# A change to a kernel

A Trainium2 kernel in Tile for eight cores. Each change is traced through the code before it is run; then its result is given, and at the end why.

## The inputs

From the reference program:

~~~python
kernel_name = 'mk_recurrent_d1_jaxref_r8_d548a4'
~~~

The reference program's inputs, by name, type and shape, before any split over the cores:

~~~text
L0_attn_X: bfloat16 [4, 1024, 128]
L0_attn_Wq: bfloat16 [128, 1024]
L0_attn_Wk: bfloat16 [128, 1024]
L0_attn_Wv: bfloat16 [128, 1024]
L0_attn_Wpost: bfloat16 [1024, 128]
L0_ffn_weight: bfloat16 [128, 128]
L0_ffn_bias: bfloat16 [128]
~~~

## The kernel

This version passes the check below.

~~~python
from concourse import mybir
import concourse.bass as bass
from concourse.masks import make_identity
from concourse.libnrt import PhysicalAddress, TRN2_NUM_CORES_PER_NODE as NODE
from concourse.kernels.custom_comms.operand import DstId, remote_transfer
from concourse.kernels.custom_comms.subchip_allgather import get_dma_mask_from_physical, logical_to_physical_core_id
F32 = mybir.dt.float32
BF = mybir.dt.bfloat16
F16 = mybir.dt.float16
I32 = mybir.dt.int32
AF = mybir.ActivationFunctionType
ALU = mybir.AluOpType
AX = mybir.AxisListType
ET = mybir.EngineType
SHIFT = 64.0
NB = 8
NCH = 8 * NB
def input_shard_spec():
    return {"L0_attn_X": (("core_a", "core_b"), "hbm", None)}
def kernel(tc, ins, outs):
    nc = tc.nc
    out = outs[0]
    X = ins["L0_attn_X"]
    with (
        tc.sbuf_pool(name="c", bufs=1) as cp,
        tc.sbuf_pool(name="pp", bufs=12) as pp,
        tc.sbuf_pool(name="wk", bufs=2) as wp,
        tc.psum_pool(name="s", bufs=3) as sp,
        tc.psum_pool(name="a", bufs=2) as ap_,
        tc.manual_schedule(engines={ET.PE, ET.Activation, ET.DVE, ET.Pool, ET.SP}),
    ):
        x = cp.tile([128, 4, 128], BF, name="x")
        nc.sync.dma_start(out=x[:], in_=X[0, :, :].rearrange("(p t) d -> p t d", t=4))
        Wk = cp.tile([128, 1024], BF, name="Wk")
        Wq = cp.tile([128, 1024], BF, name="Wq")
        Wv = cp.tile([128, 1024], BF, name="Wv")
        Wp = cp.tile([128, NB, 128], BF, name="Wp")
        Wf = cp.tile([128, 128], BF, name="Wf")
        bz = cp.tile([128, 128], BF, name="bz")
        oh = cp.tile([128, 128], BF, name="oh")
        nc.scalar.dma_start(out=Wk[:, 0:256], in_=ins["L0_attn_Wk"][:, 0:256])
        nc.sync.dma_start(out=Wq[:, 0:256], in_=ins["L0_attn_Wq"][:, 0:256])
        nc.scalar.dma_start(out=Wv[:, 0:256], in_=ins["L0_attn_Wv"][:, 0:256])
        nc.sync.dma_start(out=Wk[:, 256:1024], in_=ins["L0_attn_Wk"][:, 256:1024])
        nc.sync.dma_start(out=Wq[:, 256:1024], in_=ins["L0_attn_Wq"][:, 256:1024])
        nc.sync.dma_start(out=Wv[:, 256:1024], in_=ins["L0_attn_Wv"][:, 256:1024])
        nc.sync.dma_start(out=Wf[:], in_=ins["L0_ffn_weight"][:, :])
        nc.sync.dma_start(out=Wp[:], in_=ins["L0_attn_Wpost"][:, :].rearrange("(k p) o -> p k o", p=128))
        warm = cp.tile([128, 512], BF, name="warm")
        nc.vector.memset(warm[:], 0.0)
        eps = cp.tile([128, 1], F32, name="eps")
        nc.vector.memset(eps[:], 1e-5)
        jk = cp.tile([128, 1], F32, name="jk")
        idt = cp.tile([128, 128], F16, name="idt")
        make_identity(nc, idt[:])
        V = [cp.tile([128, 4, 4, 66], F16, name=f"V{g}") for g in range(4)]
        Vo = [cp.tile([128, 4, 4, 66], F16, name=f"Vo{g}") for g in range(4)]
        K_ = [cp.tile([128, 512], F16, name=f"K{p}") for p in range(NB)]
        Q_ = [cp.tile([128, 512], F16, name=f"Q{p}") for p in range(NB)]
        Ko = [cp.tile([128, 512], F16, name=f"Ko{p}") for p in range(NB)]
        for g in range(4):
            nc.gpsimd.memset(V[g][:, :, :, 64:66], 1.0)
        Wm = ap_.tile([128, 512], F32, name="A")
        def dummy(n, w=512):
            for _ in range(n):
                nc.tensor.matmul(Wm[:, 0:w], lhsT=warm[:, 0:128], rhs=warm[:, 0:w], start=True, stop=True)
        dummy(10)
        shared = [t[:] for t in Ko] + [t[:] for t in Vo]
        cc_cm = tc.collective(replica_groups=[list(range(8))], shared_outs=shared, sems=12)
        cc = cc_cm.__enter__()
        def exchange(k, src, dst):
            for arm in tc.SwitchCoreId([ET.Pool], n=NODE):
                pa = PhysicalAddress(arm.pa.node_id, arm.pa.rid, arm.pa.pnc ^ 1)
                cc.remote_dma_fused([remote_transfer(
                    dst_ids=[DstId(rid=pa.rid, pnc=pa.pnc)],
                    dma_engine_mask=get_dma_mask_from_physical(arm.pa.phys, pa.phys),
                    remote_sem=cc.sems[k].sem, src=src, dst=dst)])
            cc.wait_inc(cc.sems[k], 16, acquire=[dst])
        st = cp.tile([128, 4, 6], F32, name="st")
        mv = cp.tile([128, 4, 2], F32, name="mv")
        rs = cp.tile([128, 4], F32, name="rs")
        xn = cp.tile([128, 4, 128], F16, name="xn")
        xnT = cp.tile([128, 512], F16, name="xnT")
        for t in range(4):
            nc.vector.bn_stats(out=st[:, t, :], in_=x[:, t, :])
        for t in range(4):
            nc.vector.bn_aggr(out=mv[:, t, :], in_=st[:, t, :])
        nc.scalar.activation(rs[:], mv[:, :, 1], AF.Sqrt, bias=eps[:])
        nc.scalar.activation(jk[:], eps[:], AF.Exp)
        nc.vector.reciprocal(rs[:], rs[:])
        T0 = sp.tile([128, 4, 128], F16, name="S")
        for t in range(4):
            nc.vector.tensor_scalar(out=xn[:, t, :], in0=x[:, t, :], scalar1=mv[:, t, 0:1],
                                    scalar2=rs[:, t : t + 1], op0=ALU.subtract, op1=ALU.mult)
            nc.tensor.transpose(T0[:, t, :], xn[:, t, :], idt[:])
        dummy(2)
        nc.vector.tensor_copy(out=xnT[:], in_=T0[:].rearrange("p t d -> p (t d)"))
        AT = cp.tile([128, NB, 512], F16, name="AT")
        R = cp.tile([128, NB, 2, 4], F32, name="R")
        st_ = {}
        def projKQ(p, first=False):
            S = sp.tile([128, 2, 512], F32, name="S")
            for i, W in enumerate((Wk, Wq)):
                nc.tensor.matmul(S[:, i, :], lhsT=W[:, p * 128 : p * 128 + 128], rhs=xnT[:], start=True, stop=True)
            if first:
                dummy(3)
            nc.vector.tensor_copy(out=K_[p][:], in_=S[:, 0, :])
            if first:
                nc.scalar.copy(Q_[p][:], S[:, 1, :])
            else:
                nc.vector.tensor_copy(out=Q_[p][:], in_=S[:, 1, :])
            exchange(p, K_[p][:], Ko[p][:])
        def projV(S, g, half):
            for i in range(2):
                kt = 2 * half + i
                nc.tensor.matmul(S[:, i * 256 : i * 256 + 256], lhsT=xnT[:, kt * 128 : kt * 128 + 128],
                                 rhs=Wv[:, g * 256 : g * 256 + 256], start=True, stop=True)
        def evacV(S, g, half):
            Sv = S.rearrange("p (k h e) -> p k h e", k=2, e=64)
            nc.vector.tensor_copy(out=V[g][:, 2 * half : 2 * half + 2, :, 0:64], in_=Sv)
            if half == 1:
                exchange(8 + g, V[g][:], Vo[g][:])
        def scores(i):
            p, kt = divmod(i, 8)
            S = sp.tile([128, 1024], F32, name="S")
            for h in range(2):
                hs = slice(64 * h, 64 * h + 64)
                ks = slice((kt % 4) * 128, (kt % 4) * 128 + 128)
                K = (K_ if kt < 4 else Ko)[p][hs, ks]
                nc.tensor.matmul(S[:, h * 512 : h * 512 + 512], lhsT=K, rhs=Q_[p][hs, :], start=True, stop=True)
            P = pp.tile([128, 1024], BF, name="P")
            nc.scalar.activation(P[:], S[:], AF.Exp, bias=-SHIFT, scale=0.125)
            st_[i] = P
        def av(i):
            p, kt = divmod(i, 8)
            if kt == 0:
                st_[("A", p)] = [ap_.tile([128, 512], F32, name="A") for _ in range(2)]
            A = st_[("A", p)]
            P = st_.pop(i)
            Vt = (V if kt < 4 else Vo)[p // 2]
            for h in range(2):
                for q in range(4):
                    o = h * 512 + q * 128
                    nc.tensor.matmul(A[h][:, q * 65 : q * 65 + 65], lhsT=P[:, o : o + 128],
                                     rhs=Vt[:, kt % 4, (2 * p + h) % 4, 0:65], start=(kt == 0 and q == 0),
                                     stop=kt == 7, skip_group_check=True)
            if kt == 7:
                norm(p)
        def norm(p):
            A = st_.pop(("A", p))
            An = wp.tile([128, 4, 128], F16, name="An")
            for h in range(2):
                Av = A[h][:, 0:260].rearrange("p (q e) -> p q e", e=65)
                nc.vector.reciprocal(R[:, p, h, :], Av[:, :, 64])
                nc.vector.tensor_tensor(out=An[:, :, 64 * h : 64 * h + 64], in0=Av[:, :, 0:64],
                                        in1=R[:, p, h, :].unsqueeze(2).to_broadcast([128, 4, 64]), op=ALU.mult)
            st_[("An", p)] = An
        def trans(T, p):
            An = st_.pop(("An", p))
            for t in range(4):
                nc.tensor.transpose(T[:, t * 128 : t * 128 + 128], An[:, t, :], idt[:])
        xf = cp.tile([128, 4, 128], F32, name="xf")
        nm = cp.tile([128, 4], F32, name="nm")
        g2 = cp.tile([128, 512], F32, name="g2")
        xg = cp.tile([128, 512], F32, name="xg")
        xd = cp.tile([128, 4, 128], F16, name="xd")
        wd = cp.tile([128, 128], F16, name="wd")
        xdT = cp.tile([128, 5, 128], F16, name="xdT")
        every = [cp.tile([128, 8, 256], BF, name=f"every{j}") for j in range(2)]
        def ffn_x():
            nc.gpsimd.tensor_scalar(out=nm[:], in0=mv[:, :, 0], scalar1=-1.0, scalar2=1.0, op0=ALU.mult, op1=ALU.mult)
            for t in range(4):
                nc.gpsimd.tensor_scalar(out=xf[:, t, :], in0=x[:, t, :], scalar1=nm[:, t : t + 1],
                                        scalar2=rs[:, t : t + 1], op0=ALU.add, op1=ALU.mult)
            nc.gpsimd.memset(bz[:], 0.0)
            nc.gpsimd.memset(oh[:], 0.0)
            nc.gpsimd.memset(oh[0:1, :], 1.0)
            nc.sync.dma_start(out=bz[0:1, :], in_=ins["L0_ffn_bias"][None, :])
        def clear():
            for j in range(2):
                nc.gpsimd.memset(every[j][:], 0.0)
        def quant(src, nb, dst, tag):
            mx = cp.tile([128, nb], F32, name="mx" + tag)
            sc = cp.tile([128, nb], F32, name="sc" + tag)
            rc = cp.tile([128, nb], F32, name="rc" + tag)
            y = cp.tile([128, nb, 32], F32, name="y" + tag)
            m = cp.tile([128, nb, 32], F32, name="m" + tag)
            z = cp.tile([128, nb, 32], F32, name="z" + tag)
            bc = lambda t: t[:].unsqueeze(2).to_broadcast([128, nb, 32])
            def q0():
                nc.vector.tensor_reduce(out=mx[:], in_=src, axis=AX.X, op=ALU.max, apply_absolute_value=True)
                nc.vector.tensor_scalar(out=sc[:], in0=mx[:], scalar1=1.0 / 7.5, scalar2=1e-30, op0=ALU.mult, op1=ALU.max)
                nc.vector.reciprocal(rc[:], sc[:])
                nc.gpsimd.tensor_tensor(out=y[:], in0=src, in1=bc(rc), op=ALU.mult)
            def q1():
                nc.vector.tensor_scalar(out=m[:].bitcast(I32), in0=y[:].bitcast(I32), scalar1=0x7F800000, scalar2=None,
                                        op0=ALU.bitwise_and)
                nc.vector.tensor_scalar(out=m[:], in0=m[:], scalar1=1.0, scalar2=1.5 * 2.0**20, op0=ALU.max, op1=ALU.mult)
                nc.vector.scalar_tensor_tensor(out=z[:], in0=y[:], scalar=-1e-6, in1=m[:], op0=ALU.add, op1=ALU.add)
                nc.gpsimd.tensor_tensor(out=z[:], in0=z[:], in1=m[:], op=ALU.subtract)
                nc.gpsimd.tensor_tensor(out=dst, in0=z[:], in1=bc(sc), op=ALU.mult)
            return q0, q1
        wq0, wq1 = quant(Wf[:].rearrange("p (b k) -> p b k", k=32), 4, wd[:].rearrange("p (b k) -> p b k", k=32), "w")
        xq0, xq1 = quant(xf[:].rearrange("p t (b k) -> p (t b) k", k=32), 16, xd[:].rearrange("p t (b k) -> p (t b) k", k=32), "x")
        def ffn_t():
            T = sp.tile([128, 5, 128], F16, name="S")
            for t in range(4):
                nc.tensor.transpose(T[:, t, :], xd[:, t, :], idt[:])
            nc.tensor.transpose(T[:, 4, :], wd[:], idt[:])
            nc.vector.tensor_copy(out=xdT[:], in_=T[:])
        def ffn_m():
            H = sp.tile([128, 4, 128], F32, name="S")
            for t in range(4):
                nc.tensor.matmul(H[:, t, :], lhsT=xdT[:, t, :], rhs=xdT[:, 4, :], start=t == 0, stop=False, skip_group_check=True)
                nc.tensor.matmul(H[:, t, :], lhsT=oh[:], rhs=bz[:], start=False, stop=True, skip_group_check=True)
            Hf = H[:].rearrange("p t d -> p (t d)")
            th = cp.tile([128, 512], F32, name="th")
            nc.scalar.activation(th[:], Hf, AF.Tanh, scale=0.5)
            nc.vector.scalar_tensor_tensor(out=g2[:], in0=th[:], scalar=1.0, in1=Hf, op0=ALU.add, op1=ALU.mult)
            fl = lambda t: t[:].rearrange("p t d -> p (t d)")
            nc.gpsimd.tensor_scalar(out=xf[:], in0=xf[:], scalar1=0.5, scalar2=1.0, op0=ALU.mult, op1=ALU.mult)
            nc.gpsimd.tensor_tensor(out=xg[:], in0=fl(xf), in1=g2[:], op=ALU.mult)
            nc.gpsimd.tensor_tensor(out=xg[:], in0=xg[:], in1=fl(x), op=ALU.add)
        projKQ(0, first=True)
        nxt = {"s": 0, "a": 0}
        def do_s():
            scores(nxt["s"])
            nxt["s"] += 1
        def do_a(lag):
            if nxt["a"] < nxt["s"] - lag:
                av(nxt["a"])
                nxt["a"] += 1
        def slotK(b):
            if b + 1 < NB:
                projKQ(b + 1)
            else:
                ffn_m()
        def slotT(b):
            S = sp.tile([128, 1024], F32, name="S")
            T = S[:, 0:256].bitcast(F16)
            if b > 0:
                trans(T, b - 1)
            if b < 6:
                projV(S[:, 512:1024], 1 + b // 2, b % 2)
            if b > 0:
                nc.vector.tensor_copy(out=AT[:, b - 1, :], in_=T)
            if b < 6:
                evacV(S[:, 512:1024], 1 + b // 2, b % 2)
            elif b == 6:
                ffn_t()
        extra = {(1, 0): wq0, (1, 3): wq1, (1, 8): clear, (2, 0): xq0, (2, 8): xq1}
        PAT = "asssaaKaasassaTass"
        for b in range(NB):
            n = 0
            for ch in PAT:
                if ch == "s":
                    do_s()
                    if b == 0 and n == 0:
                        S = sp.tile([128, 1024], F32, name="S")
                        projV(S[:, 0:512], 0, 0)
                        projV(S[:, 512:1024], 0, 1)
                        evacV(S[:, 0:512], 0, 0)
                        evacV(S[:, 512:1024], 0, 1)
                        ffn_x()
                    n += 1
                elif ch == "a":
                    do_a(4 if b < NB - 1 else 3)
                elif ch == "K":
                    slotK(b)
                elif ch == "T":
                    slotT(b)
                f = extra.pop((b, n), None)
                if f:
                    f()
        cc_cm.__exit__(None, None, None)
        cc2_cm = tc.collective(replica_groups=[list(range(8))], shared_outs=[e[:] for e in every], sems=2, stream="gather")
        cc2 = cc2_cm.__enter__()
        while nxt["a"] < NCH:
            do_a(0)
        S = sp.tile([128, 1024], F32, name="S")
        T = S[:, 0:256].bitcast(F16)
        trans(T, NB - 1)
        nc.vector.tensor_copy(out=AT[:, NB - 1, :], in_=T)
        G = cp.tile([128, NB, 512], F16, name="G")
        res = [cp.tile([128, 256], BF, name=f"res{j}") for j in range(2)]
        for j in range(2):
            sl = slice(j * 256, j * 256 + 256)
            O = sp.tile([128, 256], F32, name="S")
            nc.scalar.activation(G[:, 0 : NB - 1, sl], AT[:, 0 : NB - 1, sl], AF.Gelu)
            nc.scalar.activation(G[:, NB - 1, sl], AT[:, NB - 1, sl], AF.Gelu)
            for p in range(NB):
                for t in range(2):
                    nc.tensor.matmul(O[:, t * 128 : t * 128 + 128], lhsT=G[:, p, (2 * j + t) * 128 : (2 * j + t) * 128 + 128],
                                     rhs=Wp[:, p, :], start=(p == 0 and t == 0), stop=p == NB - 1, skip_group_check=True)
            tmp = cp.tile([128, 256], F32, name=f"tmp{j}")
            nc.vector.scalar_tensor_tensor(out=tmp[:], in0=O[:], scalar=0.5, in1=g2[:, sl], op0=ALU.mult, op1=ALU.mult)
            nc.vector.tensor_tensor(out=res[j][:], in0=tmp[:], in1=xg[:, sl], op=ALU.add)
        for arm in tc.SwitchCoreId([ET.Pool], n=4 * NODE):
            r = arm.logical % 8
            dst = logical_to_physical_core_id((arm.logical - r) % NODE, arm.node_id_4, trn_type="TRN2")
            pa = PhysicalAddress.from_phys(dst)
            for j in range(2):
                cc2.remote_dma_fused([remote_transfer(
                    dst_ids=[DstId(rid=pa.rid, pnc=pa.pnc)],
                    dma_engine_mask=get_dma_mask_from_physical(arm.pa.phys, dst),
                    remote_sem=cc2.sems[j].sem, src=res[j][:], dst=every[j][:, r, :])])
            if r == 0:
                tot = 0
                for q in range(8):
                    src = logical_to_physical_core_id((arm.logical + q) % NODE, arm.node_id_4, trn_type="TRN2")
                    tot += bin(get_dma_mask_from_physical(src, dst)).count("1")
                for j in range(2):
                    cc2.wait_inc(cc2.sems[j], tot, acquire=[every[j][:]])
        cc2_cm.__exit__(None, None, None)
        ov = out[:, :, :].rearrange("b (h p t) d -> p b h (t d)", h=2, t=4)
        for j in range(2):
            nc.sync.dma_start(out=ov[:, :, :, j * 256 : j * 256 + 256], in_=every[j][:].rearrange("p (b h) f -> p b h f", h=2))
~~~

## The check

Each version is built for the chip and then run in the instruction-level simulator with its race detector on. The run must end, and the outputs must be finite and agree with the reference within bounds. A version can fail by a data race, a semaphore race, a deadlock, NaN or inf, wrong values, a read of memory that it has not written, or a refusal by the build. The simulator fills memory that was never written with NaN and refuses most reads of bytes that still belong to an earlier tile. Tile gives a tile its slot at its first write; tiles of one tag take their slots in the order in which the code first writes them, while other ready work may be reordered; a deadlock over slots is found when the kernel is built.

## Change 1, to the kernel above

~~~diff
--- before.py
+++ after.py
@@ -26,7 +26,7 @@
         tc.sbuf_pool(name="pp", bufs=12) as pp,
         tc.sbuf_pool(name="wk", bufs=2) as wp,
         tc.psum_pool(name="s", bufs=3) as sp,
-        tc.psum_pool(name="a", bufs=2) as ap_,
+        tc.psum_pool(name="a", bufs=1) as ap_,
         tc.manual_schedule(engines={ET.PE, ET.Activation, ET.DVE, ET.Pool, ET.SP}),
     ):
         x = cp.tile([128, 4, 128], BF, name="x")
@@ -60,10 +60,10 @@
         Ko = [cp.tile([128, 512], F16, name=f"Ko{p}") for p in range(NB)]
         for g in range(4):
             nc.gpsimd.memset(V[g][:, :, :, 64:66], 1.0)
-        Wm = ap_.tile([128, 512], F32, name="A")
+        Wm = ap_.tile([128, 2, 512], F32, name="A")
         def dummy(n, w=512):
             for _ in range(n):
-                nc.tensor.matmul(Wm[:, 0:w], lhsT=warm[:, 0:128], rhs=warm[:, 0:w], start=True, stop=True)
+                nc.tensor.matmul(Wm[:, 0, 0:w], lhsT=warm[:, 0:128], rhs=warm[:, 0:w], start=True, stop=True)
         dummy(10)
         shared = [t[:] for t in Ko] + [t[:] for t in Vo]
         cc_cm = tc.collective(replica_groups=[list(range(8))], shared_outs=shared, sems=12)
@@ -99,16 +99,20 @@
         R = cp.tile([128, NB, 2, 4], F32, name="R")
         st_ = {}
         def projKQ(p, first=False):
-            S = sp.tile([128, 2, 512], F32, name="S")
-            for i, W in enumerate((Wk, Wq)):
-                nc.tensor.matmul(S[:, i, :], lhsT=W[:, p * 128 : p * 128 + 128], rhs=xnT[:], start=True, stop=True)
+            if first:
+                SK = sp.tile([128, 512], F32, name="S")[:]
+                SQ = sp.tile([128, 512], F32, name="S")[:]
+            else:
+                S = sp.tile([128, 2, 512], F32, name="S")
+                SK, SQ = S[:, 0, :], S[:, 1, :]
+            nc.tensor.matmul(SK, lhsT=Wk[:, p * 128 : p * 128 + 128], rhs=xnT[:], start=True, stop=True)
+            nc.tensor.matmul(SQ, lhsT=Wq[:, p * 128 : p * 128 + 128], rhs=xnT[:], start=True, stop=True)
+            nc.vector.tensor_copy(out=K_[p][:], in_=SK)
             if first:
                 dummy(3)
-            nc.vector.tensor_copy(out=K_[p][:], in_=S[:, 0, :])
-            if first:
-                nc.scalar.copy(Q_[p][:], S[:, 1, :])
+                nc.scalar.copy(Q_[p][:], SQ)
             else:
-                nc.vector.tensor_copy(out=Q_[p][:], in_=S[:, 1, :])
+                nc.vector.tensor_copy(out=Q_[p][:], in_=SQ)
             exchange(p, K_[p][:], Ko[p][:])
         def projV(S, g, half):
             for i in range(2):
@@ -134,14 +138,14 @@
         def av(i):
             p, kt = divmod(i, 8)
             if kt == 0:
-                st_[("A", p)] = [ap_.tile([128, 512], F32, name="A") for _ in range(2)]
+                st_[("A", p)] = ap_.tile([128, 2, 512], F32, name="A")
             A = st_[("A", p)]
             P = st_.pop(i)
             Vt = (V if kt < 4 else Vo)[p // 2]
             for h in range(2):
                 for q in range(4):
                     o = h * 512 + q * 128
-                    nc.tensor.matmul(A[h][:, q * 65 : q * 65 + 65], lhsT=P[:, o : o + 128],
+                    nc.tensor.matmul(A[:, h, q * 65 : q * 65 + 65], lhsT=P[:, o : o + 128],
                                      rhs=Vt[:, kt % 4, (2 * p + h) % 4, 0:65], start=(kt == 0 and q == 0),
                                      stop=kt == 7, skip_group_check=True)
             if kt == 7:
@@ -149,11 +153,10 @@
         def norm(p):
             A = st_.pop(("A", p))
             An = wp.tile([128, 4, 128], F16, name="An")
-            for h in range(2):
-                Av = A[h][:, 0:260].rearrange("p (q e) -> p q e", e=65)
-                nc.vector.reciprocal(R[:, p, h, :], Av[:, :, 64])
-                nc.vector.tensor_tensor(out=An[:, :, 64 * h : 64 * h + 64], in0=Av[:, :, 0:64],
-                                        in1=R[:, p, h, :].unsqueeze(2).to_broadcast([128, 4, 64]), op=ALU.mult)
+            Av = A[:, :, 0:260].rearrange("p h (q e) -> p h q e", e=65)
+            nc.vector.reciprocal(R[:, p], Av[:, :, :, 64])
+            nc.vector.tensor_tensor(out=An[:].rearrange("p q (h e) -> p h q e", h=2), in0=Av[:, :, :, 0:64],
+                                    in1=R[:, p].unsqueeze(3).to_broadcast([128, 2, 4, 64]), op=ALU.mult)
             st_[("An", p)] = An
         def trans(T, p):
             An = st_.pop(("An", p))
@@ -162,7 +165,7 @@
         xf = cp.tile([128, 4, 128], F32, name="xf")
         nm = cp.tile([128, 4], F32, name="nm")
         g2 = cp.tile([128, 512], F32, name="g2")
-        xg = cp.tile([128, 512], F32, name="xg")
+        xg = cp.tile([128, 512], F16, name="xg")
         xd = cp.tile([128, 4, 128], F16, name="xd")
         wd = cp.tile([128, 128], F16, name="wd")
         xdT = cp.tile([128, 5, 128], F16, name="xdT")
@@ -219,8 +222,8 @@
             nc.vector.scalar_tensor_tensor(out=g2[:], in0=th[:], scalar=1.0, in1=Hf, op0=ALU.add, op1=ALU.mult)
             fl = lambda t: t[:].rearrange("p t d -> p (t d)")
             nc.gpsimd.tensor_scalar(out=xf[:], in0=xf[:], scalar1=0.5, scalar2=1.0, op0=ALU.mult, op1=ALU.mult)
-            nc.gpsimd.tensor_tensor(out=xg[:], in0=fl(xf), in1=g2[:], op=ALU.mult)
-            nc.gpsimd.tensor_tensor(out=xg[:], in0=xg[:], in1=fl(x), op=ALU.add)
+            nc.gpsimd.tensor_tensor(out=xf[:], in0=xf[:], in1=g2[:].rearrange("p (t d) -> p t d", t=4), op=ALU.mult)
+            nc.gpsimd.tensor_tensor(out=xg[:], in0=fl(xf), in1=fl(x), op=ALU.add)
         projKQ(0, first=True)
         nxt = {"s": 0, "a": 0}
         def do_s():
@@ -249,7 +252,7 @@
             elif b == 6:
                 ffn_t()
         extra = {(1, 0): wq0, (1, 3): wq1, (1, 8): clear, (2, 0): xq0, (2, 8): xq1}
-        PAT = "asssaaKaasassaTass"
+        PAT = "aasssaaKasasssaaTs"
         for b in range(NB):
             n = 0
             for ch in PAT:
@@ -283,16 +286,19 @@
         nc.vector.tensor_copy(out=AT[:, NB - 1, :], in_=T)
         G = cp.tile([128, NB, 512], F16, name="G")
         res = [cp.tile([128, 256], BF, name=f"res{j}") for j in range(2)]
+        dummy(4)
         for j in range(2):
             sl = slice(j * 256, j * 256 + 256)
             O = sp.tile([128, 256], F32, name="S")
-            nc.scalar.activation(G[:, 0 : NB - 1, sl], AT[:, 0 : NB - 1, sl], AF.Gelu)
-            nc.scalar.activation(G[:, NB - 1, sl], AT[:, NB - 1, sl], AF.Gelu)
-            for p in range(NB):
-                for t in range(2):
-                    nc.tensor.matmul(O[:, t * 128 : t * 128 + 128], lhsT=G[:, p, (2 * j + t) * 128 : (2 * j + t) * 128 + 128],
-                                     rhs=Wp[:, p, :], start=(p == 0 and t == 0), stop=p == NB - 1, skip_group_check=True)
-            tmp = cp.tile([128, 256], F32, name=f"tmp{j}")
+            for lo, hi in ((0, 4), (4, 7), (7, 8)):
+                nc.scalar.activation(G[:, lo:hi, sl], AT[:, lo:hi, sl], AF.Gelu)
+                for p in range(lo, hi):
+                    for t in range(2 * j, 2 * j + 2):
+                        nc.tensor.matmul(O[:, (t % 2) * 128 : (t % 2) * 128 + 128], lhsT=G[:, p, t * 128 : t * 128 + 128],
+                                         rhs=Wp[:, p, :], start=(p == 0 and t % 2 == 0), stop=p == NB - 1, skip_group_check=True)
+                if hi < 8 or j == 0:
+                    dummy(2, 256)
+            tmp = cp.tile([128, 256], F16, name=f"tmp{j}")
             nc.vector.scalar_tensor_tensor(out=tmp[:], in0=O[:], scalar=0.5, in1=g2[:, sl], op0=ALU.mult, op1=ALU.mult)
             nc.vector.tensor_tensor(out=res[j][:], in0=tmp[:], in1=xg[:, sl], op=ALU.add)
         for arm in tc.SwitchCoreId([ET.Pool], n=4 * NODE):
~~~

### Trace

1. The hunks, in order.
 - Pool `a`: `bufs=2` becomes `bufs=1`, tag `A`.
 - `Wm` becomes `[128, 2, 512]`; `dummy` writes `Wm[:, 0, 0:w]`.
 - `projKQ`: the first call takes two one-bank tiles of tag `S` instead of one two-bank tile; the K copy moves ahead of `dummy(3)`.
 - `av`: one two-bank `A` tile per `p` instead of two one-bank tiles.
 - `norm`: one reciprocal and one multiply over both heads.
 - `xg` becomes F16; `ffn_m` multiplies into `xf`, then adds into `xg`.
 - `PAT` is reordered.
 - Tail: `dummy(4)` before the last loop, Gelu in three pieces, `dummy(2, 256)` after pieces, `tmp` in F16.

2. PSUM space. An `A` slot is 2 × 512 × 4 = 4096 bytes, two banks, times one buffer. Tag `S` is at most 4096 bytes, two banks, times three. The sum is 2 + 6 = 8 banks, exactly the eight that the Trainium skill gives each partition. Before it was 2 × 1 + 6 = 8. Space closes.

3. `projKQ(0, first=True)`. Earlier `S` tiles: only `T0`, whose last reader is the `xnT` copy. `SK` and `SQ` can take the two slots left over, and `S` for `scores(0)` takes `T0`'s slot. Each matmul writes 512 fp32 columns, one bank. Reads of `SK` by VectorE and `SQ` by ScalarE are now in different slots, so the two engines do not meet in a bank. `exchange(0, ...)` still follows the write of `K_[0]`. This closes.

4. `norm`. `Av` is `[128, 2, 4, 65]` from a view `p h (q e)` with 260 of 512 columns per head. `R[:, p]` is `[128, 2, 4]`, which matches `Av[:, :, :, 64]`. The output `An[:].rearrange("p q (h e) -> p h q e", h=2)` has strides 64, 128, 1 for h, q, e, so head `h` lands at column `64 * h`, as before. Each operand has three free dims, and only one input, `Av`, is in PSUM; `R` is in SBUF. The span over two banks stays in the same partitions; a VectorE read of several banks by one instruction is allowed. The start flag in `av` is at `kt == 0 and q == 0` for each `h`; head h lies in its own bank, so the clear by one head does not touch the other. This closes.

5. `PAT = "aasssaaKasasssaaTs"`. The s count is 3 + 1 + 3 + 1 = 8; the a count is 2 + 2 + 1 + 1 + 2 = 8.
 - b = 0, lag 4: no `av` until s = 7, then a = 1, 2; s ends at 8.
 - b = 1: a = 3, 4; s = 11; a = 5, 6; a = 7; s = 12; a = 8; s = 15; a = 9, 10; then T. `trans(T, 0)` needs `norm(0)`, done with the eighth `av`. It is there.
 - b = 2: a = 12, then 14, 15, 16, 18 before T; `norm(1)` needs 16. It is there.
 The middle trips repeat this pattern. Most outstanding `P` tiles: 15 − 8 = 7, below 12. `extra` keys with n = 0, 3, 8 are all reached, since n is 8 after the last character. `projKQ(b + 1)` comes before `scores(8 * (b + 1))`. V group 1, written at T in b = 0 and b = 1, is first read by PE at `av(16)` in b = 2. This closes.

6. `xg` and `tmp`. `xf` is F32 `[128, 4, 128]`, `g2` viewed as `(t d)` matches. The quantizer's read of `xf` in `xq0` is at b = 2, and `ffn_m` runs at K of b = 7, so overwriting `xf` is late enough. All three operands are in SBUF, so GpSimd may read them. F16 rounding of about 2^-11 relative is smaller than that of the BF `res`. This closes.

7. Tail pieces. `(0, 4), (4, 7), (7, 8)` cover 0 to 7. `start` is true only at p = 0 and t % 2 = 0, one clear per `O` bank; `stop` at p = 7. The second half's first write overwrites where bits are clear. The dummies write `Wm`, a different bank from `O`, so the clear by their `start=True` does not touch `O`. The sums close.

8. The new late use of `Wm`. The name `Wm` is bound once, at the top, and `dummy` closes over it; no line rebinds it. Its accessors are now `dummy(10)`, `dummy(2)`, `dummy(3)`, then `dummy(4)` and the `dummy(2, 256)` calls in the tail. In the passing code the last accessor was `dummy(3)` in `projKQ(0)`, before any `av`.
 Can the `A` tile of `p = 0` get its slot? The pool has `bufs=1` and tag `A`. `Wm` took that one slot at its first write in `dummy(10)`. A tile's release depends on all its accessors, so the slot is free only after the last `dummy(2, 256)`, which is in the tail at j = 1 after piece (4, 7).
 `av(0)` writes `A[:, 0, 0:65]` with `start=True` in b = 0, and that first write must wait for the slot.

9. Could the tail dummies run before `av(0)`? They read only `warm`, which is ready. But `tc.manual_schedule(engines={ET.PE, ...})` names PE, which points to the written order on that engine, and in that order the dummies stand behind `av(0)`, behind all 64 `av` calls and `trans(T, NB - 1)`. The O matmuls between the dummies also need `AT`, thus `norm`, thus the `A` tiles. So `av(0)` waits for the release of `Wm`, and the release waits for matmuls that PE issues after `av(0)`.

10. Was one buffer fatal without the tail calls? With `dummy(3)` last, `Wm` would be released early and `A` for p = 0 would follow; p = 1 would wait for `norm(0)`, whose reads stand before `av(8)`. So `bufs=1` alone is not the fault; it meets the late dummies, and no second slot relieves them.

11. Ranking. Steps 2 to 7 found no failure. The cycle over the only slot of tag `A` is certain once PE keeps the written order, and it is met while slots are assigned, before any value is computed. The forecast is a deadlock reported at the build, at the first `A` tile of `av(0)`.

Verdict before the run: it deadlocks (chance of passing: 4 in 100).

### Result

The version deadlocked.

~~~text
concourse.bass_interp.DeadlockException: Deadlock detected!
Tile A_694 (needed by I-695, InstMatmult from kernel.py::148) is waiting for a slot of tag 'A' (without tag= or offset=, a tile's tag is its name) of pool 'a' (bufs=1); all of that tag's slots are held by A_174.
If the tiles on a line above must be live at the same time, raise bufs= for their tag or give some of them another tag.
Core 0, ins I-696, InstMatmult from kernel.py::148 deadlocked waiting for instruction I-695, InstMatmult from kernel.py::148 to start in instruction I-696
Core 0, ins I-697, InstMatmult from kernel.py::148 deadlocked waiting for instruction I-696, InstMatmult from kernel.py::148 to start in instruction I-697
Core 0, ins I-699, InstMatmult from kernel.py::148 deadlocked waiting for instruction I-697, InstMatmult from kernels/tile_own_e
~~~

## Trying a fix

Steps 8 and 9 found it: `A_694`, needed by I-695, is likely `A` of `av(0)`, and `A_174` is likely `Wm`, holding tag `A`'s only slot (`bufs=1`) for the tail dummies. Those need a tile of their own, first written after the last `norm`.

~~~diff
--- before.py
+++ after.py
@@ -287,4 +287,5 @@
         G = cp.tile([128, NB, 512], F16, name="G")
         res = [cp.tile([128, 256], BF, name=f"res{j}") for j in range(2)]
+        Wm = ap_.tile([128, 2, 512], F32, name="A")
         dummy(4)
         for j in range(2):
~~~

`dummy` looks up `Wm` when called, so the early tile ends at `dummy(3)` and `av(0)` can take the slot. The new tile waits for `norm(7)`, whose matmuls and reads stand before `dummy(4)`; no cycle remains. PSUM stays at 2 + 6 = 8 banks. The remaining risk is a fault in the merged `norm` or the F16 tiles that the deadlock hid; the trace found none, so a pass is likely. Chance of passing: 91 in 100.

The patched version passed the check.

The run confirms that a tail tile bound before `dummy(4)` removes the deadlock, and that the rest of the change passes with `bufs=1`; the patched version was not run on a chip. No run tested the other hunks alone. The patch cures the fault and keeps the whole change. The new tile's wait for `norm(7)` is one that `trans(T, NB - 1)`, written before `dummy(4)` on PE, already makes. A tail tile of tag `S` is another place to mend, which no run tried.

## Why change 1 failed

The deciding rule is Tile's: a tile's release depends on all its accessors, so its slot is freed only after the last of them. In the first kernel the last use of `Wm` was `dummy(3)`, ahead of every `av`, so the `A` tiles could follow it in its slot. That early last use, more than the second buffer, protected these lines. Change 1 moved the last use of `Wm` into the tail, behind `av(0)` on PE, while `av(0)` needed the slot that `Wm` held.

On a chip. The build stops while the instructions are being ordered, so no program exists and nothing reaches a chip.

The trace in hindsight. Steps 8 and 9 decided it, and both hold. Step 9 infers the written order on PE from `manual_schedule`, whose definition is not printed; the deadlock agrees with it. Step 10's claim that one buffer alone is not fatal is borne out by the patched version, which keeps `bufs=1`. That version also keeps the code closed in steps 2 to 7.

To carry over. When a change adds late uses of a tile made early, or cuts `bufs` for its tag, find that tile's last accessor and check that no other tile of the tag must be written before it while the slots are all held.
